# Layer norms, grouped gated cross-attention and a block-quantised gated feed-forward

A Trainium2 kernel in raw Bass, and a series of changes to it. Each change is traced through the code, then its result is given.

The kernel walks NB batches of two 128-row tiles, normalises x, combines it with the context through three small products and a group normalisation, and sends the result through a gated feed-forward whose operands are rounded in blocks of 16. Gate, up and down weights are staged in SBUF, quantised in place, then turned by the tensor engine in 34 sets. Each set goes through PSUM twice: `turn_weights` transposes it for a high part, and `turn_again` transposes it again and subtracts that part, which leaves the low part. The scalar engine's `weights_hi` and `weights_lo` copy the two parts out of `pairs[:, 1, k % 2]`. Counting semaphores order the engines, and the preparation calls are interleaved by hand with the first tiles' work before the steady loops begin.

## The inputs

The reference program's inputs, by name, type and shape:

~~~text
x: float32 [32, 256, 512]
ctx_1024: float32 [32, 256, 512]
L0_xattn_Wt: float32 [256, 256]
L0_xattn_Wp: float32 [256, 256]
L0_xattn_Wg: float32 [256, 256]
L0_xattn_Wz: float32 [8, 32, 32]
L0_xattn_gamma: float32 [256]
L0_xattn_beta: float32 [256]
L0_ffn_w_gate: float32 [1408, 512]
L0_ffn_w_up: float32 [1408, 512]
L0_ffn_w_down: float32 [512, 1408]
~~~

## The kernel

This version passes the check below. Parts that the changes do not touch are left out, as marked.

~~~python
from contextlib import ExitStack
import concourse.bass as bass
from concourse import mybir
P = 128
F32 = mybir.dt.float32
F16 = mybir.dt.float16
BF16 = mybir.dt.bfloat16
F32R = mybir.dt.float32r
U32 = mybir.dt.uint32
ALU = mybir.AluOpType
ACT = mybir.ActivationFunctionType
AX_X = mybir.AxisListType.X
BLK = 16
EPS = 1e-5
SCALE = 0.125
SIXTH = 1.0 / 6.0
TINY = 1e-12
EXPONENT = 0x7F800000
GRAIN = 2.0 ** 22 * (1.0 + 2.0 ** -7)
SNAP_BELOW = 1.0 - 2.0 ** -22
XS = 2.0 ** 8
QS = 2.0 ** 10
def at_least(eng, sem, n):
    if isinstance(n, int) and n <= 0:
        return
    eng.wait_ge(sem, n)
def wait_apart(eng, always, sem, n):
    eng.wait_ge(always, 1)
    eng.wait_ge(sem, n)
def build(nc, x, ctx_in, Wt, Wp, Wg, Wz, gamma, beta, w_gate, w_up, w_down, out):
    NB, C, D = x.shape
    H = w_gate.shape[0]
    G = Wz.shape[0]
    CG = C // G
    HT = C // P
    NT = NB * HT
    KD = D // P
    KH = H // P
    GROUPS = 4
    GW = H // GROUPS
    XB, HB = D // BLK, H // BLK
    SETS = [(0, 4), (4, 4), (8, 3)]
    assert HT == 2 and KD == 4 and KH == 11 and GW <= 512 and GW % BLK == 0 and CG == 32
    WCOLS = KD * H
    WCH = WCOLS // H
    HALF = WCOLS // 2
    PARTS = ((0, 0), (0, 1), (1, 0))
    with ExitStack() as stack:
        def sb(name, shape, dt=F32):
            return stack.enter_context(nc.sbuf_tensor(name, shape, dt))
        def psum(name, shape, dt=F32):
            return stack.enter_context(nc.psum_tensor(name, shape, dt))
        def sem(name):
            return stack.enter_context(nc.semaphore(name))
# ... lines 55 to 131 left out
        HPIECES = ((0, H // 2), (H // 2, H))
# ... lines 133 to 159 left out
        w_q_done = sem("w_q_done")
        w_turned = sem("w_turned")
        w_hi_done = sem("w_hi_done")
        w_rest_done = sem("w_rest_done")
        w_lo_done = sem("w_lo_done")
        x_loaded = sem("x_loaded")
# ... lines 166 to 181 left out
        u_copied = sem("u_copied")
        pg_summed = sem("pg_summed")
        u_summed = sem("u_summed")
        u_mean_made = sem("u_mean_made")
# ... lines 186 to 190 left out
        spread_done = sem("spread_done")
        w_ready = sem("w_ready")
        aff_steps = sem("aff_steps")
        v_ready = sem("v_ready")
# ... lines 195 to 233 left out
        o_written = [sem(f"o_written{s}") for s in range(2)]
        x_dram = x.rearrange("b (h p) d -> b p h d", p=P)
        c_dram = ctx_in.rearrange("b (h p) d -> b p h d", p=P)
        o_dram = out.rearrange("b (h p) d -> (b h) p d", p=P)
        raw_dram = [w_gate.rearrange("(r p) k -> p r k", p=P), w_up.rearrange("(r p) k -> p r k", p=P),
                    w_down.rearrange("(r p) k -> p r k", p=P)]
        def blocks(ap):
            return ap.rearrange("p (b e) -> p b e", e=BLK)
        def over_block(ap):
            n = ap.shape[1]
            return ap.unsqueeze(2).to_broadcast([P, n, BLK])
        weight_sets = []
        for m in range(3):
            if m < 2:
                for r in range(KH):
                    cols = [r * D + k * P for k in range(KD)]
                    weight_sets.append((m, cols, (cols[-1] + P - 1) // H,
                                        [w1[m][part][:, :, r * P:(r + 1) * P] for part in range(2)]))
            else:
                for r in range(KD):
                    for k0, nk in SETS:
                        cols = [r * H + (k0 + k) * P for k in range(nk)]
                        weight_sets.append((m, cols, r,
                                            [w2[part][:, k0:k0 + nk, r * P:(r + 1) * P] for part in range(2)]))
        sets_of_half = sum(1 for m, cols, *_ in weight_sets if m * WCOLS + cols[0] < HALF)
        def staged_half(f):
            return up_staged[:, (f - 2) * HALF:(f - 1) * HALF] if f in (2, 3) else raw[:, (0, 1, 0, 0, 2, 0)[f], :]
        def staged(m, col, width):
            return staged_half(2 * m + col // HALF)[:, col % HALF:col % HALF + width]
        UP0, DOWN0, CHUNKS = WCH, 2 * WCH, 3 * WCH
        ALL_SETS = len(weight_sets)
        DOWN_SET0 = sum(1 for m, *_ in weight_sets if m < 2)
        def sets_before(n):
            return sum(1 for m, _, chunk, _ in weight_sets if WCH * m + chunk < n)
        def sets_for_group(c):
            last = ((c + 1) * GW - 1) // P
            return KH + last + 1
        def pair_of(j, s, c):
            return int(j * c == 3) if isinstance(j, int) and j < HT else (s + 1 + c) % 2
        def scores_pair(t, s):
            return 0 if isinstance(t, int) and t < 2 * HT else s
        block = stack.enter_context(nc.Block())
        @block.sync
        def _(sp):
            def load_x(b):
                at_least(sp, q_norm, HT * b)
                at_least(sp, xc_ready, HT * b)
                sp.dma_start(x_in[:], x_dram[b]).then_inc(x_loaded, 16)
            def load_ctx(b):
                at_least(sp, c_ready, HT * b)
                at_least(sp, xc_ready, HT * b)
                sp.dma_start(c_in[:], c_dram[b]).then_inc(c_loaded, 16)
            def load_raw(f):
                m, n = divmod(f, 2)
                dst = staged_half(f)
                if m == 2:
                    sp.dma_start(dst.rearrange("p (r k) -> p r k", k=H),
                                 raw_dram[m][:, 2 * n:2 * n + 2, :]).then_inc(raw_loaded[f], 16)
                else:
                    r, rest = divmod(HALF, D)
                    whole = dst[:, 0:r * D] if n == 0 else dst[:, rest:]
                    part = dst[:, r * D:] if n == 0 else dst[:, 0:rest]
                    sp.dma_start(whole.rearrange("p (r k) -> p r k", k=D),
                                 raw_dram[m][:, n * (r + 1):n * (r + 1) + r, :]).then_inc(raw_loaded[f], 16)
                    sp.dma_start(part, raw_dram[m][:, r, n * rest:(n + 1) * rest]).then_inc(raw_loaded[f], 16)
            def turn_x(t, s):
                made = t + 1 if isinstance(t, int) else sp.to_reg(t + 1)
                wait_apart(sp, minus_made, x_lo_done, made)
                sp.dma_start_transpose(xT_parts[s][:].rearrange("p a k n -> p (a k) n"),
                                       xq_parts.rearrange("p a k -> p (a k)")).then_inc(x_turned, 16)
            def turn_h(j):
                made = 2 * j + 2 if isinstance(j, int) else sp.to_reg(2 * j + 2)
                wait_apart(sp, minus_made, h_lo_done, made)
                sp.dma_start_transpose(hT_parts[:].rearrange("p a k n -> p (a k) n"),
                                       hq_parts.rearrange("p a k -> p (a k)")).then_inc(h_turned, 16)
            def store(j, s):
                sp.wait_ge(o_ready, j + 1)
                sp.dma_start(o_dram[j], o_sb[:, s, :]).then_inc(o_written[s], 16)
            load_x(0)
            for f in range(2):
                load_raw(f)
            for n, w in enumerate((Wt, Wp, Wg)):
                sp.dma_start(w_nat[:, n], w.rearrange("(h p) c -> p h c", p=P)).then_inc(attw_loaded, 16)
            sp.dma_start(wz_nat, Wz.rearrange("(h g) o c -> (g o) h c", h=HT)).then_inc(attw_loaded, 16)
            load_ctx(0)
            with nc.allow_non_contiguous_dma("512 numbers"):
                for n, w in enumerate((gamma, beta)):
                    sp.dma_start(gb[:, n, :], w.rearrange("(h p) -> p h", p=P)).then_inc(vectors_loaded, 16)
            for f in range(2, 5):
                load_raw(f)
            load_x(1)
            load_ctx(1)
            sp.wait_ge(w_rest_done, sets_of_half)
            load_raw(5)
            turn_x(0, 0)
            turn_x(1, 1)
            load_x(2)
            load_ctx(2)
            turn_h(0)
            turn_x(2, 0)
            store(0, 0)
            def body(i):
                ahead = not isinstance(i, int) or i + 2 < NB
                more = not isinstance(i, int) or i + 1 < NB
                for s in range(HT):
                    j = HT * i + s
                    if ahead and s == 0:
                        load_x(i + 2)
                    if ahead and s == 1:
                        load_ctx(i + 2)
                    turn_h(j - 1)
                    if more or s == 0:
                        turn_x(j + 1, 1 - s)
                    store(j - 1, 1 - s)
            with sp.Fori(1, NB - 2) as i:
                body(i)
            body(NB - 2)
            body(NB - 1)
            turn_h(NT - 1)
            store(NT - 1, 1)
            for s in range(2):
                sp.wait_ge(o_written[s], 16 * (NT // 2))
        @block.tensor
        def _(pe):
            def scores(t, s):
                pair = scores_pair(t, s)
                pe.wait_ge(q_ready, (t - s) + HT)
                for n, (wT, src, done) in enumerate(((wpT, q_parts, p_done), (wgT, c_parts, g_done),
                                                     (wuT, c_parts, u_done))):
                    if n == 1:
                        pe.wait_ge(c_ready, (t - s) + HT)
                    if n == 2:
                        at_least(pe, u_copied, t)
                        at_least(pe, w_ready, t)
                    dst = ubank[:, :] if n == 2 else pairs[:, pair, n, :]
                    for k in range(HT):
                        for wpart, part in PARTS:
                            mm = pe.matmul(dst, wT[wpart][:, k, s * P:(s + 1) * P], src[part][:, k, :],
                                           start=(k == 0 and wpart == 0 and part == 0), stop=(k == HT - 1 and wpart == 1))
                    mm.then_inc(done, 1)
            def group_means(t):
                pe.wait_ge(u_copied, t + 1)
                pe.wait_ge(pg_summed, t + 1)
                pe.wait_ge(rowst_ready, t + 1)
                pe.matmul(ubank[:, 0:3], gmean[:, :], rowst[:, :], start=True, stop=True).then_inc(grp_done, 1)
            def group_spread(t):
                pe.wait_ge(sq_steps, 2 * t + 2)
                pe.wait_ge(grp_copied, t + 1)
                pe.matmul(ubank[:, 4:5], gmean[:, :], att[:, 1:2], start=True, stop=True).then_inc(spread_done, 1)
            def hidden(j, s, c):
                pair = pair_of(j, s, c)
                for k in range(KD):
                    for part, wpart in PARTS:
                        for n in range(2):
                            mm = pe.matmul(pairs[:, pair, n, 0:GW], xT[s][part][:, k, :],
                                           w1[n][wpart][:, k, c * GW:(c + 1) * GW],
                                           start=(k == 0 and part == 0 and wpart == 0), stop=(k == KD - 1 and part == 1))
                mm.then_inc(gu_done, 1)
            def output(j):
                at_least(pe, o_ready, j)
                pe.wait_ge(h_turned, 16 * j + 16)
                for k in range(KH):
                    for part, wpart in PARTS:
                        mm = pe.matmul(obank[:, :], hT[part][:, k, :], w2[wpart][:, k, :],
                                       start=(k == 0 and part == 0 and wpart == 0), stop=(k == KH - 1 and part == 1))
                mm.then_inc(o_done, 1)
            def turn_weights(k):
                m, cols, _, _ = weight_sets[k]
                pe.wait_ge(w_q_done, WCH * m + weight_sets[k][2] + 1)
                at_least(pe, w_lo_done, k - 1)
                for c, col in enumerate(cols):
                    mm = pe.transpose(pairs[:, 1, k % 2, c * P:(c + 1) * P], staged(m, col, P), ident[:, :])
                mm.then_inc(w_turned, 1)
            def turn_again(k):
                m, cols, _, dst = weight_sets[k]
                pe.wait_ge(w_hi_done, k + 1)
                for c, col in enumerate(cols):
                    pe.matmul(pairs[:, 1, k % 2, c * P:(c + 1) * P], staged(m, col, P), ident[:, :],
                              start=(c == 0), stop=False)
                pe.matmul(pairs[:, 1, k % 2, 0:len(cols) * P].rearrange("p (c n) -> p c n", n=P), minus_ident[:, :], dst[0],
                          start=False, stop=True).then_inc(w_rest_done, 1)
            def top_of_rows(m):
                pe.wait_ge(w_rowmax_done, m + 1)
                pe.matmul(ubank[0:1, P:2 * P], w_max[:, m:m + 1], ident[:, :], start=True,
                          stop=True).then_inc(w_row_turned, 1)
            def spread_top(m):
                pe.wait_ge(w_top_done, m + 1)
                pe.matmul(ubank[:, 2 * P:2 * P + 1], ones_row[:, :], w_top[:, m:m + 1], start=True,
                          stop=True).then_inc(w_allmax_done, 1)
            def unit_read(m):
                pe.wait_ge(w_small, 3 * m + 1)
            pe.wait_ge(ident_made, 2)
            pe.wait_ge(attw_loaded, 64)
            for n in range(2):
                for k in range(HT):
                    for s in range(HT):
                        mm = pe.transpose(tbank[:, n, k * HT + s, :], w_nat[:, 1 + n, s, k * P:(k + 1) * P], ident[:, :])
                mm.then_inc(attw_in_psum, 1)
            pe.wait_ge(diag_made, P // CG)
            for s in range(HT):
                mm = pe.transpose(obank[:, s * P:(s + 1) * P], wz_bd[:, s, :], ident[:, :])
            mm.then_inc(attw_in_psum, 1)
            pe.wait_ge(attw_copied, 3)
            for k in range(HT):
                for s in range(HT):
                    mm = pe.matmul(pairs[:, 1, 0, (k * HT + s) * P:(k * HT + s + 1) * P], w_nat[:, 0, s, k * P:(k + 1) * P], wzT[:, s, :],
                                   start=True, stop=True)
            mm.then_inc(attw_in_psum, 1)
            pe.wait_ge(ones_made, 1)
            top_of_rows(0)
            spread_top(0)
            pe.wait_ge(attw_split, 3)
            pe.wait_ge(consts_made, 1)
            pe.wait_ge(minus_made, 1)
            unit_read(0)
            scores(0, 0)
            turn_weights(0)
            turn_weights(1)
            turn_again(0)
            turn_again(1)
            group_means(0)
            turn_weights(2)
            turn_weights(3)
            turn_again(2)
            turn_weights(4)
            turn_again(3)
            turn_again(4)
            group_spread(0)
            turn_weights(5)
            turn_weights(6)
            turn_again(5)
            turn_weights(7)
            turn_again(6)
            turn_again(7)
            top_of_rows(1)
            spread_top(1)
            turn_weights(8)
            turn_weights(9)
            turn_again(8)
            turn_weights(10)
            turn_again(9)
            turn_again(10)
            unit_read(1)
            pe.wait_ge(pg_summed, 1)
            scores(1, 1)
            turn_weights(11)
            turn_weights(12)
            turn_again(11)
            turn_again(12)
            group_means(1)
            turn_weights(13)
            turn_weights(14)
            turn_again(13)
            turn_weights(15)
            turn_again(14)
            turn_again(15)
            pe.wait_ge(x_turned, 16)
            pe.wait_ge(pg_summed, 2)
            pe.wait_ge(w_lo_done, sets_for_group(0))
            hidden(0, 0, 0)
            group_spread(1)
            turn_weights(16)
            turn_weights(17)
            turn_again(16)
            turn_weights(18)
            turn_again(17)
            turn_again(18)
            pe.wait_ge(h_done, 1)
            pe.wait_ge(w_lo_done, sets_for_group(1))
            hidden(0, 0, 1)
            turn_weights(19)
            turn_weights(20)
            turn_again(19)
            turn_weights(21)
            turn_again(20)
            turn_again(21)
            pe.wait_ge(h_done, 2)
            pe.wait_ge(w_lo_done, sets_for_group(2))
            hidden(0, 0, 2)
            pe.wait_ge(h_done, 3)
            pe.wait_ge(w_lo_done, sets_for_group(3))
            hidden(0, 0, 3)
            top_of_rows(2)
            spread_top(2)
            unit_read(2)
            pe.wait_ge(h_done, 4)
            scores(2, 0)
            pe.wait_ge(pg_summed, 3)
            pe.wait_ge(x_turned, 32)
            hidden(1, 1, 0)
            group_means(2)
            turn_weights(22)
            turn_weights(23)
            turn_again(22)
            turn_weights(24)
            turn_again(23)
            turn_again(24)
            group_spread(2)
            pe.wait_ge(h_done, 5)
            scores(3, 1)
            turn_weights(25)
            turn_weights(26)
            turn_again(25)
            turn_weights(27)
            turn_again(26)
            turn_again(27)
            pe.wait_ge(pg_summed, 4)
            hidden(1, 1, 1)
            group_means(3)
            turn_weights(28)
            turn_weights(29)
            turn_again(28)
            turn_weights(30)
            turn_again(29)
            turn_again(30)
            pe.wait_ge(h_done, 6)
            hidden(1, 1, 2)
            group_spread(3)
            turn_weights(31)
            turn_weights(32)
            turn_again(31)
            turn_weights(33)
            turn_again(32)
            turn_again(33)
            pe.wait_ge(w_lo_done, ALL_SETS)
            hidden(1, 1, 3)
            output(0)
            def body(i):
                more = not isinstance(i, int) or i + 1 < NB
                for s in range(HT):
                    j = HT * i + s
                    if more:
                        pe.wait_ge(h_done, GROUPS * (j - 1) + 3)
                        scores(j + 2, s)
                    pe.wait_ge(x_turned, 16 * j + 16)
                    for c in range(GROUPS):
                        if c == 1 and more:
                            pe.wait_ge(pg_summed, j + 3)
                        else:
                            pe.wait_ge(h_done, GROUPS * j + (c - 1 if c else 0))
                        hidden(j, s, c)
                        if c == 1 and more:
                            group_means(j + 2)
                        if c == 3 and more:
                            group_spread(j + 2)
                    output(j - 1)
            with pe.Fori(1, NB - 2) as i:
                body(i)
            body(NB - 2)
            body(NB - 1)
            output(NT - 1)
        @block.scalar
        def _(act):
            def copy_p(t, s):
                act.wait_ge(p_done, t + 1)
                at_least(act, pg_summed, t)
                nc.scalar.copy(p_sb[:, :], pairs[:, scores_pair(t, s), 0, :]).then_inc(p_copied, 1)
            def copy_u(t):
                act.wait_ge(u_done, t + 1)
                at_least(act, v_ready, t)
                nc.scalar.activation(u_sb[:, :], ubank[:, :], ACT.Identity, accum_out=u_sum[:, 0:1]).then_inc(u_copied, 1)
            def u_moments(t):
                at_least(act, grp_done, t)
                at_least(act, sq_steps, 2 * t)
                act.wait_ge(u_copied, t + 1)
                nc.scalar.activation(rowst[:, 1:2], u_sum[:, 0:1], ACT.Identity, scale=-1.0 / D).then_inc(u_mean_made, 1)
                act.wait_ge(u_mean_made, t + 1)
                nc.scalar.activation(u_dev[:, :], u_sb[:, :], ACT.Square, bias=rowst[:, 1:2],
                                     accum_out=u_sum[:, 1:2]).then_inc(u_squared, 1)
                act.wait_ge(u_squared, t + 1)
                nc.scalar.activation(rowst[:, 2:3], u_sum[:, 1:2], ACT.Identity, scale=1.0 / D).then_inc(rowst_ready, 1)
            def affine(t):
                act.wait_ge(aff_steps, 8 * t + 8)
                at_least(act, x1_ready, t)
                nc.scalar.activation(v_sb[:, :], u_sb[:, :], ACT.Identity, bias=att[:, 10:11],
                                     scale=att[:, 8:9]).then_inc(v_ready, 1)
            def x_hi(t):
                act.wait_ge(xq_ready, t + 1)
                if isinstance(t, int) and t == 0:
                    act.wait_ge(w_rest_done, sets_before(WCH))
                at_least(act, x_turned, 16 * t)
                nc.scalar.copy(xq_parts[:, 0, :], xq[:, :]).then_inc(x_hi_done, 1)
            def h_hi(j):
                at_least(act, h_turned, 16 * j)
                for r, (a, b) in enumerate(HPIECES):
                    act.wait_ge(hq_ready, 2 * j + r + 1)
                    nc.scalar.copy(hq_parts[:, 0, a:b], hq[:, a:b]).then_inc(h_hi_done, 1)
            def ctx_hi(b):
                act.wait_ge(c_loaded, 16 * b + 16)
                at_least(act, u_done, HT * b)
                nc.scalar.copy(c_parts[0][:, :, :], c_in[:, :, :]).then_inc(c_hi_done, 1)
            def q_hi(b):
                act.wait_ge(q_norm, HT * b + HT)
                at_least(act, p_done, HT * b)
                nc.scalar.copy(q_parts[0][:, :, :], q[:, :, :]).then_inc(q_hi_done, 1)
            def grain(m, y, y_done, count, done):
                act.wait_ge(y_done, count)
                nc.scalar.activation(m, y, ACT.Abs, scale=GRAIN).then_inc(done, 1)
            def weights_hi(k):
                m, cols, _, dst = weight_sets[k]
                act.wait_ge(w_turned, k + 1)
                if k == DOWN_SET0:
                    act.wait_ge(w_rest_done, DOWN_SET0)
                nc.scalar.copy(dst[0], pairs[:, 1, k % 2, 0:len(cols) * P].rearrange("p (c n) -> p c n",
                                                                                     n=P)).then_inc(w_hi_done, 1)
            def weights_lo(k):
                m, cols, _, dst = weight_sets[k]
                act.wait_ge(w_rest_done, k + 1)
                nc.scalar.copy(dst[1], pairs[:, 1, k % 2, 0:len(cols) * P].rearrange("p (c n) -> p c n",
                                                                                     n=P)).then_inc(w_lo_done, 1)
            def scale_all(m):
                act.wait_ge(w_gain_done, m + 1)
                act.wait_ge(w_rowmax_done, m + 1)
                nc.scalar.activation(w_scale[m % 2][:, :], w_scale[m % 2][:, :], ACT.Identity,
                                     scale=w_gain[:, m:m + 1]).then_inc(w_scaled, 1)
            def weight_grain(n):
                m, c = divmod(n, WCH)
                at_least(act, w_r_done, n - 1)
                grain(wm[n % 2], staged(m, c * H, H), w_y_done, n + 1, w_grain_done)
            def silu_group(j, s, c):
                act.wait_ge(gu_done, GROUPS * j + c + 1)
                at_least(act, h_done, GROUPS * j + c - 1)
                nc.scalar.activation(silu[:, c % 2, :], pairs[:, pair_of(j, s, c), 0, 0:GW], ACT.Silu,
                                     scale=w_unit[:, 0:1]).then_inc(silu_done, 1)
            act.wait_ge(ident_made, 2)
            nc.scalar.activation(minus_ident[:, :], ident[:, :], ACT.Identity, scale=-1.0).then_inc(minus_made, 1)
            act.wait_ge(diag_zeroed, 1)
            act.wait_ge(attw_loaded, 64)
            for r in range(0, P, CG):
                nc.scalar.copy(wz_bd[r:r + CG, :, r:r + CG], wz_nat[r:r + CG]).then_inc(diag_made, 1)
            for n, (dst, src) in enumerate(((wpT[0], tbank[:, 0].rearrange("p a b -> p (a b)")),
                                            (wgT[0], tbank[:, 1].rearrange("p a b -> p (a b)")),
                                            (wzT, obank[:, 0:HT * P]), (wuT[0], pairs[:, 1, 0, :]))):
                act.wait_ge(attw_in_psum, n + 1)
                nc.scalar.copy(dst[:, :, :].rearrange("p a b -> p (a b)"), src).then_inc(attw_copied, 1)
            ctx_hi(0)
            q_hi(0)
            act.wait_ge(consts_made, 1)
            act.wait_ge(attw_split, 2)
            weight_grain(0)
            weight_grain(1)
            scale_all(0)
            copy_p(0, 0)
            copy_u(0)
            u_moments(0)
            weight_grain(2)
            weights_hi(0)
            weights_hi(1)
            weights_lo(0)
            weights_lo(1)
            weight_grain(3)
            weights_hi(2)
            weights_hi(3)
            weights_lo(2)
            weights_hi(4)
            weights_lo(3)
            weights_lo(4)
            weight_grain(4)
            weights_hi(5)
            weights_hi(6)
            weights_lo(5)
            weights_hi(7)
            weights_lo(6)
            weights_lo(7)
            affine(0)
            weight_grain(5)
            scale_all(1)
            weights_hi(8)
            weights_hi(9)
            weights_lo(8)
            weights_hi(10)
            weights_lo(9)
            weights_lo(10)
            copy_p(1, 1)
            copy_u(1)
            u_moments(1)
            grain(xm[:, :], xn[:, :], x_y_done, 1, x_grain_done)
            weight_grain(6)
            weights_hi(11)
            weights_hi(12)
            weights_lo(11)
            weights_lo(12)
            x_hi(0)
            weight_grain(7)
            weights_hi(13)
            weights_hi(14)
            weights_lo(13)
            weights_hi(15)
            weights_lo(14)
            weights_lo(15)
            ctx_hi(1)
            silu_group(0, 0, 0)
            weights_hi(16)
            weights_hi(17)
            weights_lo(16)
# ... lines 729 to 823 left out
        def _(dve):
            def to_y(y, src, rinv, done):
                nc.vector.scalar_tensor_tensor(out=blocks(y), in0=blocks(src), scalar=SNAP_BELOW, in1=over_block(rinv),
                                               op0=ALU.mult, op1=ALU.mult).then_inc(done, 1)
            def power(m, y, done):
                nc.vector.tensor_scalar(m.bitcast(U32), y.bitcast(U32), EXPONENT, None, ALU.bitwise_and).then_inc(done, 1)
            def snap_add(y, m, done):
                nc.vector.scalar_tensor_tensor(out=y, in0=m, scalar=GRAIN, in1=y, op0=ALU.max, op1=ALU.add).then_inc(done, 1)
            def snap_back(y, m, done):
                nc.vector.scalar_tensor_tensor(out=y, in0=m, scalar=GRAIN, in1=y, op0=ALU.max,
                                               op1=ALU.subtract).then_inc(done, 1)
            def to_q(q_out, y, scale, factor, done):
                nc.vector.scalar_tensor_tensor(out=blocks(q_out), in0=blocks(y), scalar=-factor, in1=over_block(scale),
                                               op0=ALU.mult, op1=ALU.mult).then_inc(done, 1)
            def block_max(dst, src, done):
                nc.vector.tensor_reduce(dst, blocks(src), AX_X, ALU.max, apply_absolute_value=True).then_inc(done, 1)
            def fp4_scale(dst, amax, done):
                nc.vector.tensor_scalar(dst, amax, SIXTH, TINY, ALU.mult, ALU.max).then_inc(done, 1)
# ... lines 842 to 848 left out
            def normalise1(b):
                dve.wait_ge(ln1_rstd, b + 1)
                at_least(dve, q_ready, HT * b)
                for s in range(HT):
                    nc.vector.tensor_scalar(q[:, s, :], x_in[:, s, :], ln1_mv[:, s, 0:1], ln1_rs[:, s, 1:2],
                                            ALU.subtract, ALU.mult).then_inc(q_norm, 1)
            def sum_pg(t, s):
                at_least(dve, grp_done, t)
                at_least(dve, sq_steps, 2 * t)
                dve.wait_ge(p_copied, t + 1)
                dve.wait_ge(g_done, t + 1)
                nc.vector.scalar_tensor_tensor(out=p_sb[:, :], in0=pairs[:, scores_pair(t, s), 1, :], scalar=1.0, in1=p_sb[:, :],
                                               op0=ALU.mult, op1=ALU.mult, accum_out=rowst[:, 0:1]).then_inc(pg_summed, 1)
            def copy_group(t):
                dve.wait_ge(grp_done, t + 1)
                at_least(dve, aff_steps, 8 * t)
                nc.vector.tensor_copy(grp[:, :], ubank[:, 0:3]).then_inc(grp_copied, 1)
            def variance(t):
                dve.wait_ge(spread_done, t + 1)
                dve.wait_ge(aff_steps, 8 * t + 2)
                nc.vector.scalar_tensor_tensor(out=att[:, 11:12], in0=ubank[:, 4:5], scalar=grp[:, 2:3], in1=att[:, 3:4],
                                               op0=ALU.add, op1=ALU.mult).then_inc(w_ready, 1)
            def residual(t, s):
                dve.wait_ge(v_ready, t + 1)
                dve.wait_ge(xc_ready, t + 1)
                at_least(dve, o_ready, t - 3)
                nc.vector.tensor_tensor(x1[:, t % 4, :], v_sb[:, :], xc[:, s, :], ALU.add).then_inc(x1_ready, 1)
            def x1_moments(t):
                wait_apart(dve, diag_zeroed, x1_ready, t + 1)
                nc.vector.bn_stats(ln2_st[:, :], x1[:, t % 4, :]).then_inc(ln2_stats, 1)
            def x1_mean(t):
                wait_apart(dve, diag_zeroed, ln2_stats, t + 1)
                nc.vector.bn_aggr(ln2_mv[:, :], ln2_st[:, :]).then_inc(ln2_mean, 1)
            def normalise2(t):
                dve.wait_ge(ln2_rstd, t + 1)
                at_least(dve, xq_ready, t)
                nc.vector.tensor_scalar(xn[:, :], x1[:, t % 4, :], ln2_mv[:, 0:1], ln2_rs[:, 1:2],
                                        ALU.subtract, ALU.mult).then_inc(xn_ready, 1)
            def x_first(t):
                dve.wait_ge(xn_ready, t + 1)
                block_max(x_amax[:, :], xn[:, :], x_amax_done)
            def x_scales(t):
                dve.wait_ge(x_amax_done, t + 1)
                fp4_scale(x_scale[:, :], x_amax[:, :], x_scale_done)
                dve.wait_ge(x_scale_done, t + 1)
                nc.vector.reciprocal(x_rinv[:, :], x_scale[:, :]).then_inc(x_rinv_done, 1)
            def x_y(t):
                dve.wait_ge(x_rinv_done, t + 1)
                to_y(xn[:, :], xn[:, :], x_rinv[:, :], x_y_done)
# ... lines 898 to 905 left out
            def h_first(j):
                dve.wait_ge(h_done, GROUPS * j + GROUPS)
                block_max(h_amax[:, :], h[:, :], h_amax_done)
# ... lines 909 to 926 left out
            def h_y(j):
                dve.wait_ge(h_rinv_done, j + 1)
                to_y(h[:, :], h[:, :], h_rinv[:, :], h_y_done)
            def h_snap_add(j):
                dve.wait_ge(h_grain_done, j + 1)
                snap_add(h[:, :], first_hm if isinstance(j, int) and j == 0 else hm, h_t_done)
            def h_snap_back(j):
                dve.wait_ge(h_t_done, j + 1)
                snap_back(h[:, :], first_hm if isinstance(j, int) and j == 0 else hm, h_r_done)
            def h_finish(j):
                dve.wait_ge(h_r_done, j + 1)
                dve.wait_ge(h_unit_done, j + 1)
                at_least(dve, h_hi_done, 2 * j)
                for a, b in HPIECES:
                    to_q(hq[:, a:b], h[:, a:b], h_unit[:, a // BLK:b // BLK], 1.0, hq_ready)
            def h_lo(j):
                for r, (a, b) in enumerate(HPIECES):
                    dve.wait_ge(h_hi_done, 2 * j + r + 1)
                    nc.vector.tensor_tensor(hq_parts[:, 1, a:b], hq[:, a:b], hq_parts[:, 0, a:b],
                                            ALU.subtract).then_inc(h_lo_done, 1)
            def x_lo(t):
                dve.wait_ge(x_hi_done, t + 1)
                nc.vector.tensor_tensor(xq_parts[:, 1, :], xq[:, :], xq_parts[:, 0, :],
                                        ALU.subtract).then_inc(x_lo_done, 1)
# ... lines 951 to 957 left out
            def emit(j, s, written):
                dve.wait_ge(o_done, j + 1)
                dve.wait_ge(o_unit_done, j + 1)
                at_least(dve, o_written[s], written)
                nc.vector.scalar_tensor_tensor(out=o_sb[:, s, :], in0=obank[:, :], scalar=o_unit[:, s:s + 1],
                                               in1=x1[:, (j + 4) % 4, :], op0=ALU.mult, op1=ALU.add).then_inc(o_ready, 1)
            def weight_max(m, c):
                n = WCH * m + c
                at_least(dve, w_y_done, n - DOWN0 + 1)
                if c % 2 == 0:
                    dve.wait_ge(raw_loaded[2 * m + c // 2], 16 if m == 2 else 32)
                block_max(w_rinv[m % 2][:, c * HB:(c + 1) * HB], staged(m, c * H, H), w_amax_done)
            def weight_scales(m, c):
                n = WCH * m + c
                at_least(dve, w_q_done, n - DOWN0 + 1)
                dve.wait_ge(w_amax_done, n + 1)
# ... lines 974 to 977 left out
            def weight_rowmax(m):
                dve.wait_ge(w_scale_done, WCH * m + WCH)
                nc.vector.tensor_reduce(w_max[:, m:m + 1], w_scale[m % 2][:, :], AX_X, ALU.max).then_inc(w_rowmax_done, 1)
            def weight_top(m):
                dve.wait_ge(w_row_turned, m + 1)
                nc.vector.tensor_reduce(w_top[:, m:m + 1], ubank[0:1, P:2 * P], AX_X, ALU.max).then_inc(w_top_done, 1)
# ... lines 984 to 992 left out
            def weight_round(n):
                m, c = divmod(n, WCH)
                dve.wait_ge(w_grain_done, n + 1)
                nc.vector.scalar_tensor_tensor(out=w_sum, in0=wm[n % 2], scalar=GRAIN, in1=staged(m, c * H, H), op0=ALU.max,
# ... lines 997 to 1000 left out
            def attention_lo(n, parts, count):
                dve.wait_ge(attw_copied, count)
                nc.vector.tensor_tensor(parts[1][:, :, :].rearrange("p a b -> p (a b)"),
                                        pairs[:, 1, 0, :] if n == 2 else tbank[:, n].rearrange("p a b -> p (a b)"),
                                        parts[0][:, :, :].bitcast(F32).rearrange("p a b -> p (a b)"),
                                        ALU.subtract).then_inc(attw_split, 1)
            ln1(0)
            normalise1(0)
            for c in range(WCH):
                weight_max(0, c)
                weight_scales(0, c)
# ... lines 1012 to 1169 left out
        def _(pool):
# ... lines 1171 to 1185 left out
            def inverse_root(dst, var_eps, n, count, eps_done, done):
                pool.wait_ge(eps_done, count)
                nc.gpsimd.tensor_tensor(dst, var_eps, minus_half[:, 0:n], ALU.pow).then_inc(done, 1)
            def ln1(b):
                pool.wait_ge(ln1_mean, HT * b + HT)
                nc.gpsimd.tensor_tensor(ln1_rs[:, :, 0], ln1_mv[:, :, 1], eps_col[:, :], ALU.add).then_inc(ln1_eps, 1)
                at_least(pool, q_norm, HT * b)
                inverse_root(ln1_rs[:, :, 1], ln1_rs[:, :, 0], HT, b + 1, ln1_eps, ln1_rstd)
            def add_ctx(b):
                pool.wait_ge(x_loaded, 16 * b + 16)
                pool.wait_ge(c_loaded, 16 * b + 16)
                at_least(pool, x1_ready, HT * b)
                for s in range(HT):
                    nc.gpsimd.tensor_tensor(xc[:, s, :], x_in[:, s, :], c_in[:, s, :], ALU.add).then_inc(xc_ready, 1)
            def ctx_lo(b):
                pool.wait_ge(c_hi_done, b + 1)
                for s in range(HT):
                    nc.gpsimd.tensor_tensor(c_parts[1][:, s, :], c_in[:, s, :], c_parts[0][:, s, :].bitcast(F32),
                                            ALU.subtract).then_inc(c_ready, 1)
            def q_lo(b):
                pool.wait_ge(q_hi_done, b + 1)
                for s in range(HT):
                    nc.gpsimd.tensor_tensor(q_parts[1][:, s, :], q[:, s, :], q_parts[0][:, s, :].bitcast(F32),
                                            ALU.subtract).then_inc(q_ready, 1)
            def columns(t, s):
                pool.wait_ge(grp_copied, t + 1)
                at_least(pool, w_ready, t)
                at_least(pool, v_ready, t)
                nc.gpsimd.tensor_tensor(att[:, 0:1], rowst[:, 1:2], grp[:, 1:2], ALU.subtract).then_inc(sq_steps, 1)
# ... lines 1215 to 1220 left out
            def columns_affine(t, s):
                pool.wait_ge(w_ready, t + 1)
                nc.gpsimd.tensor_tensor(att[:, 5:6], att[:, 11:12], eps_col[:, 0:1], ALU.add).then_inc(aff_steps, 1)
                pool.wait_ge(aff_steps, 8 * t + 4)
# ... lines 1225 to 1231 left out
            def root2(t):
                pool.wait_ge(ln2_mean, t + 1)
                nc.gpsimd.tensor_tensor(ln2_rs[:, 0:1], ln2_mv[:, 1:2], eps_col[:, 0:1], ALU.add).then_inc(ln2_eps, 1)
                inverse_root(ln2_rs[:, 1:2], ln2_rs[:, 0:1], 1, t + 1, ln2_eps, ln2_rstd)
            def weight_y(n):
                m, c = divmod(n, WCH)
                rinv = w_rinv[m % 2][:, c * HB:(c + 1) * HB]
                pool.wait_ge(w_inverse_done, n + 1)
# ... lines 1240 to 1244 left out
            def weight_q(n):
                m, c = divmod(n, WCH)
                pool.wait_ge(w_scaled, m + 1)
                pool.wait_ge(w_r_done, n + 1)
                nc.gpsimd.tensor_tensor(blocks(staged(m, c * H, H)), blocks(staged(m, c * H, H)),
                                        over_block(w_scale[m % 2][:, c * HB:(c + 1) * HB]), ALU.mult).then_inc(w_q_done, 1)
# ... lines 1251 to 1317 left out
_INS = ["x", "ctx_1024", "L0_xattn_Wt", "L0_xattn_Wp", "L0_xattn_Wg", "L0_xattn_Wz", "L0_xattn_gamma",
        "L0_xattn_beta", "L0_ffn_w_gate", "L0_ffn_w_up", "L0_ffn_w_down"]
def kernel(**inputs):
# ... lines 1321 to 1326 left out
    for name in _INS:
        a = _np.ascontiguousarray(inputs[name])
        arrays[f"in_{name}"] = a
        args.append(nc.dram_tensor(f"in_{name}", a.shape, _mybir.dt.from_np(a.dtype), kind="ExternalInput").ap())
    out = nc.dram_tensor("out_0", arrays["in_x"].shape, _mybir.dt.float32, kind="ExternalOutput").ap()
# ... lines 1332 to 1335 left out
~~~

## The check

Each version is built for the chip and then run in the instruction-level simulator with its race detector on. The run must end, and the outputs must be finite and agree with the reference within bounds. A version can fail by a data race (a PSUM bank conflict among them), a semaphore race, a deadlock, NaN or inf, wrong values, a read of memory that it has not written, or a refusal by the build. The simulator fills memory that was never written with NaN and refuses most reads of bytes that still belong to an earlier tile.

## Change 1, to the kernel above

~~~diff
--- before.py
+++ after.py
@@ -610,7 +610,7 @@
             def x_hi(t):
                 act.wait_ge(xq_ready, t + 1)
                 if isinstance(t, int) and t == 0:
-                    act.wait_ge(w_rest_done, sets_before(WCH))
+                    act.wait_ge(w_turned, sets_before(WCH))
                 at_least(act, x_turned, 16 * t)
                 nc.scalar.copy(xq_parts[:, 0, :], xq[:, :]).then_inc(x_hi_done, 1)
             def h_hi(j):
@@ -633,7 +633,7 @@
                 m, cols, _, dst = weight_sets[k]
                 act.wait_ge(w_turned, k + 1)
                 if k == DOWN_SET0:
-                    act.wait_ge(w_rest_done, DOWN_SET0)
+                    act.wait_ge(w_turned, DOWN_SET0 + 1)
                 nc.scalar.copy(dst[0], pairs[:, 1, k % 2, 0:len(cols) * P].rearrange("p (c n) -> p c n",
                                                                                      n=P)).then_inc(w_hi_done, 1)
             def weights_lo(k):
~~~

The change makes x_hi(0) wait for sets_before(WCH) on w_turned instead of w_rest_done, and makes weights_hi(DOWN_SET0) wait for DOWN_SET0 + 1 on w_turned instead of DOWN_SET0 on w_rest_done. Two things are to be checked: whether every turn_again read of storage shared with xq_parts precedes x_hi(0)'s write, and whether every turn_again read of storage shared with w2[0] precedes weights_hi(DOWN_SET0)'s write.

`sets_before(WCH)` counts the sets with `WCH * m + chunk < n` at n = 4: the 11 gate sets, 0 to 10. `turn_again(k)` rereads `staged(m, col, P)` and then adds 1 to `w_rest_done`, in set order. On the scalar engine `x_hi(0)` stands after `weights_lo(12)`, whose `act.wait_ge(w_rest_done, k + 1)` asks for 13. That queue is in order, so sets 0 to 12 have been reread before `x_hi(0)` writes `xq_parts`. This covers the 11 that the old line asked for, and 11 on `w_turned` is met by then too.

`DOWN_SET0` is 11 + 11 = 22, so `weights_hi(22)` now asks for 23 on `w_turned` in both lines. The 23rd increment belongs to the last transpose of `turn_weights(22)`. On the tensor engine that call stands after `turn_again(21)`, and the Trainium skill's TensorE page states that matmuls finish in program order. At 23 the rereads of sets 0 to 21 are therefore complete, the same 22 that the old wait counted, and the write to `w2[0]` follows them.

Verdict: it passes the check.

Result: the version passed the check.

## Change 2, to the kernel above

~~~diff
--- before.py
+++ after.py
@@ -502,22 +502,32 @@
             pe.wait_ge(w_lo_done, sets_for_group(1))
             hidden(0, 0, 1)
             turn_weights(19)
+            turn_again(18)
+            turn_again(19)
+            top_of_rows(2)
             turn_weights(20)
-            turn_again(19)
             turn_weights(21)
             turn_again(20)
-            turn_again(21)
+            spread_top(2)
             pe.wait_ge(h_done, 2)
             pe.wait_ge(w_lo_done, sets_for_group(2))
             hidden(0, 0, 2)
+            turn_again(21)
+            turn_weights(22)
+            turn_weights(23)
             pe.wait_ge(h_done, 3)
             pe.wait_ge(w_lo_done, sets_for_group(3))
             hidden(0, 0, 3)
-            top_of_rows(2)
-            spread_top(2)
+            turn_again(22)
+            turn_again(23)
+            turn_weights(24)
             unit_read(2)
             pe.wait_ge(h_done, 4)
             scores(2, 0)
+            turn_again(24)
+            turn_weights(25)
+            turn_weights(26)
+            turn_again(25)
             pe.wait_ge(pg_summed, 3)
             pe.wait_ge(x_turned, 32)
             hidden(1, 1, 0)
~~~

The change rewrites the tensor engine's straight-line calls from turn_weights(19) up to hidden(1, 1, 0), placing top_of_rows(2) and spread_top(2) before hidden(0, 0, 2) and putting calls for sets 18 to 26 between the hidden groups. Two things are to be checked: whether each set adds to w_turned and w_rest_done exactly once and in set order, and whether w_rowmax_done and w_top_done can reach 3 at the new positions.

Each `turn_weights` adds 1 to `w_turned` and each `turn_again` adds 1 to `w_rest_done`. The lines kept ahead of `hidden(0, 0, 1)` already call `turn_again(18)`, and the new block calls it again after `turn_weights(19)`. The lines kept after `hidden(1, 1, 0)` still turn sets 22 to 26. Sets 18 and 22 to 25 thus count twice on `w_rest_done`, and sets 22 to 26 twice on `w_turned`.

`top_of_rows(2)` and `spread_top(2)` wait for 3 on `w_rowmax_done` and `w_top_done`. Both stand behind the second `turn_again(18)`, so they cannot order it.

That second call, earliest of the repeats, writes `pairs[:, 1, 0]`. The first call brought `w_rest_done` to 19, which lets `weights_lo(18)` read the same bank. The second waits only for `w_hi_done` at 19, already reached. `turn_weights(19)` ahead of it asks `w_lo_done` for 18, which covers `weights_lo(0)` to `weights_lo(17)`. The write and the read are unordered on one bank across 128 partitions, which the Trainium skill's PSUM page calls a collision that corrupts the read.

Verdict: it fails with a data race.

Result: the version failed with a data race.

~~~text
PsumBankConflict: PSUM bank conflict (core 0): PE WRITE(pairs) and the earlier Activation READ(pairs) both use PSUM bank 2, partitions 0-31, and nothing orders them: the earlier instruction is Activation instruction #74 and engine PE is only synchronized with Activation instructions through #73. Two engines may not access one 2048-byte PSUM bank within the same 32-partition quadrant at the same time, reads included and whether or not their bytes overlap (here partitions 0-127 on Activation and 0-127 on PE): the bank is one single-ported RAM per partition and the hardware does not arbitrate. On trn2 the NEFF runs to completion and NRT reports TRAINIUM_NC_ERROR_TYPE_PSUM_COLLISION (NRT_EXEC_COMPLETED_WITH_ERR, code 1004), a colliding read can return corrupted data and a colliding Activation or DVE write is mostly dropped; measured for every pairing of a PE write, an Activation read or write and a DVE read or write in one block, clean across quadrants and across banks. Order the two with a semaphore wait, or put them on different banks. (neuron-cc's scheduler fences such pairs, in a pass concourse does not run; Tile serializes the accesses to each PSUM bank.)
[cut]
~~~

## Change 3, on top of change 1

~~~diff
--- before.py
+++ after.py
@@ -323,7 +323,7 @@
                 load_raw(f)
             load_x(1)
             load_ctx(1)
-            sp.wait_ge(w_rest_done, sets_of_half)
+            sp.wait_ge(w_turned, sets_of_half)
             load_raw(5)
             turn_x(0, 0)
             turn_x(1, 1)
~~~

The change makes the sync engine wait for sets_of_half on w_turned instead of w_rest_done before it issues load_raw(5). Two things are to be checked: whether every turn_again read of raw[:, 0, :] has finished before load_raw(5) writes there, and whether sets_of_half counts every set with columns in that half, including one that crosses HALF.

`load_raw(5)` writes `staged_half(5)`, which is `raw[:, 0, :]`, the storage of the gate's first half. Two calls read a set there: `turn_weights(k)`, which raises `w_turned`, and later `turn_again(k)`, which reads `staged(m, col, P)` a second time and raises `w_rest_done`. The tensor engine's list runs `turn_again(4)`, `group_spread(0)`, `turn_weights(5)`, `turn_weights(6)`, `turn_again(5)`. Matmuls complete in program order, so `w_turned` at 6 covers the second reads of sets 0 to 4 only.

`sets_of_half` counts gate sets with `r * D` below `HALF`, 2816. Sets 0 to 5 qualify, so it is 6. Set 5 starts at 2560 and crosses: columns 2560 and 2688 lie in `raw[:, 0, :]`, 2816 and 2944 in the other half. The count itself is right.

The order of events is then open. `turn_weights(5)` finishes, `w_turned` is 6, and the sync engine issues the load. `turn_again(5)` is still ahead, held until `w_hi_done` is 6, and must reread columns 2560 to 2815. Down weights can land on them first, and no wait orders the DMA's write after that read.

Verdict: it fails with a data race.

Result: the version failed with a data race.

~~~text
RaceCondition: Single-core race (core 0)
WRITE(raw) without proper synchronization with prior op READ(raw) which is PE instruction #90, but this WRITE is only synchronized with PE instructions through #85. The current op is SDMA packets on HWDGE queue of SP (qSPDynamicHW) engines 0,1,2,3,4,5,6,7,8,9,10,11,12,13,14,15 (#19 on engine 0).
Prior Instruction I-323 :  PE Matmult wait:S[w_hi_done]>=6 out=[dt.float32@pairs_set+1536:[[2048, 128], [1, 128]]] in=[dt.float32@ident_set:[[128, 128], [1, 128]], dt.float32@raw_set+2560:[[8448, 128], [1, 128]]] start_tensor_calc=True stop_tensor_calc=False tile_size=(128, 128) tile_position=(0, 0) 
[cut]
~~~
